# A change to a kernel

A Trainium2 kernel in Tile. Each change is traced through the code before it is run; then its result is given, and at the end why.

## The inputs

From the reference program:

~~~python
kernel_name = 'mk_adaln_d1_jaxref_r4_f4c4b8'
_drawn_inputs = setup_inputs
def setup_inputs(seed: int=0):
    np.random.seed(seed)
    _w = jnp.asarray
    def _L0_attn_setup():
        import jax, jax.numpy as jnp
        import numpy as np
        B, N, D_IN, D_OUT, H = (2, 512, 256, 256, 16)
        HEAD_DIM = D_OUT // H
        key = jax.random.key(seed)
        ks = jax.random.split(key, 8)
        s = 0.02
        return {'x': jax.random.normal(ks[0], (B, N, D_IN), dtype=jnp.float32), 'Wq': jax.random.normal(ks[1], (D_IN, D_OUT), dtype=jnp.float32) * s, 'Wk': jax.random.normal(ks[2], (D_IN, D_OUT), dtype=jnp.float32) * s, 'Wv': jax.random.normal(ks[3], (D_IN, D_OUT), dtype=jnp.float32) * s, 'Wo': jax.random.normal(ks[4], (D_OUT, D_OUT), dtype=jnp.float32) * s, 'bo': jnp.zeros((D_OUT,), dtype=jnp.float32), 'w': jax.random.uniform(ks[5], (H,), dtype=jnp.float32), 'v': jax.random.uniform(ks[6], (H,), dtype=jnp.float32)}
    _L0_attn_in = _L0_attn_setup()
    def _L0_ffn_setup():
        import jax, jax.numpy as jnp
        import numpy as np
        B, S, D = (4, 1024, 256)
        DD = 4 * D
        N_EXPERTS = 8
        CAPACITY = 1.0
        LN_EPS = 1e-05
        key = jax.random.key(seed)
        ks = jax.random.split(key, 8)
        s1 = 1.0 / np.sqrt(D)
        s2 = 1.0 / np.sqrt(DD)
        return {'x': jax.random.normal(ks[0], (B, S, D), jnp.float32), 'gate_w': jax.random.normal(ks[1], (N_EXPERTS, D), jnp.float32) * 0.02, 'ln_w': jnp.ones((D,), jnp.float32), 'ln_b': jnp.zeros((D,), jnp.float32), 'fc1s': jax.random.normal(ks[2], (N_EXPERTS, DD, D), jnp.float32) * s1, 'b1s': jax.random.normal(ks[3], (N_EXPERTS, DD), jnp.float32) * s1, 'fc2s': jax.random.normal(ks[4], (N_EXPERTS, D, DD), jnp.float32) * s2, 'b2s': jax.random.normal(ks[5], (N_EXPERTS, D), jnp.float32) * s2}
    _L0_ffn_in = _L0_ffn_setup()
    _L0_c = _w((lambda *s: np.random.randn(*s).astype(np.float32) * 0.05)(2, 256))
    _L0_wmod = _w((lambda *s: np.random.randn(*s).astype(np.float32) * 0.05)(256, 6 * 256) * 256 ** (-0.5))
    _d = {'L0_attn_x': _L0_attn_in['x'], 'L0_attn_Wq': _L0_attn_in['Wq'], 'L0_attn_Wk': _L0_attn_in['Wk'], 'L0_attn_Wv': _L0_attn_in['Wv'], 'L0_attn_Wo': _L0_attn_in['Wo'], 'L0_attn_bo': _L0_attn_in['bo'], 'L0_attn_w': _L0_attn_in['w'], 'L0_attn_v': _L0_attn_in['v'], 'L0_ffn_gate_w': _L0_ffn_in['gate_w'], 'L0_ffn_ln_w': _L0_ffn_in['ln_w'], 'L0_ffn_ln_b': _L0_ffn_in['ln_b'], 'L0_ffn_fc1s': _L0_ffn_in['fc1s'], 'L0_ffn_b1s': _L0_ffn_in['b1s'], 'L0_ffn_fc2s': _L0_ffn_in['fc2s'], 'L0_ffn_b2s': _L0_ffn_in['b2s'], 'L0_c': _L0_c, 'L0_wmod': _L0_wmod}
    _x0 = _d['L0_attn_x']
    _d['L0_attn_x'] = jax.random.normal(jax.random.fold_in(jax.random.key(seed), 1), (2, 2048, 256), dtype=_x0.dtype)
    del _x0
    return _d
def setup_inputs(seed=0):
    import zlib
    import numpy as np
    out = dict(_drawn_inputs(seed))
    spreads = {'L0_attn_bo': (0.0, 0.322), 'L0_ffn_ln_w': (1.0, 0.6), 'L0_ffn_ln_b': (0.0, 2.0)}
    factors = {'L0_attn_Wq': 8.0,
     'L0_attn_Wk': 8.0,
     'L0_attn_Wv': 8.0,
     'L0_attn_Wo': 8.0,
     'L0_attn_w': 8.0,
     'L0_attn_v': 8.0,
     'L0_ffn_b1s': 49.429,
     'L0_ffn_b2s': 64.0}
    for name, (base, spread) in spreads.items():
        noise = np.random.default_rng([zlib.crc32(name.encode()), seed]).standard_normal(out[name].shape)
        drawn = base * np.exp(spread * noise) if base else spread * noise
        out[name] = jnp.asarray(drawn.astype(out[name].dtype))
    for name, factor in factors.items():
        out[name] = (out[name] * factor).astype(out[name].dtype)
    return out
~~~

## The kernel

This version passes the check below. Parts that the changes do not touch are left out, as marked.

~~~python
from contextlib import ExitStack
import concourse.bass as bass
import concourse.tile as tile
from concourse import mybir
from concourse.bass import ds, ts
from concourse.masks import make_identity
from concourse._compat import with_exitstack
FP = mybir.dt.float32
BF = mybir.dt.bfloat16
HP = mybir.dt.float16
I32 = mybir.dt.int32
AF = mybir.ActivationFunctionType
ALU = mybir.AluOpType
AX = mybir.AxisListType
PSUM = bass.MemoryType.PSUM
DRAM = bass.MemoryType.DRAM
P = 128
B = 2
N = 2048
# ... lines 20 to 27 stand in the diff
DC = D // P
E = 8
DF = 4 * D
FC = DF // P
# ... lines 32 to 37 stand in the diff
FAR = 1024.0
def bcast_rows(row: bass.AP, n: int) -> bass.AP:
    return row.rearrange("(o d) -> o d", o=1).broadcast_to([n, row.shape[0]])
def backwards(t: bass.AP, first: int, n: int) -> bass.AP:
    return bass.AP(tensor=t.tensor, offset=t.offset + first, ap=[list(t.ap[0]), [-1, n]])
def col(v: bass.AP) -> bass.AP:
    return v.rearrange("(h o) -> h o", o=1)
@with_exitstack
def adaln_block_kernel(
    ctx: ExitStack,
    tc: tile.TileContext,
    x: bass.AP,
    wq: bass.AP,
    wk: bass.AP,
    wv: bass.AP,
    wo: bass.AP,
    bo: bass.AP,
    rw: bass.AP,
    rv: bass.AP,
    gate_wT: bass.AP,
    ln_w: bass.AP,
    ln_b: bass.AP,
    fc1T: bass.AP,
    b1T: bass.AP,
    fc2T: bass.AP,
    b2: bass.AP,
    cT: bass.AP,
    wmod: bass.AP,
    out: bass.AP,
):
    nc = tc.nc
    xr = x.rearrange("b n d -> (b n) d")
    outr = out.rearrange("b n d -> (b n) d")
    cst = ctx.enter_context(tc.tile_pool(name="cst", bufs=1))
# ... lines 72 to 81 stand in the diff
    nc.scalar.dma_start(out=lnw_sb, in_=ln_w.rearrange("(c p) -> p c", p=P))
    lnb_sb = cst.tile([P, DC], FP, name="lnb_sb")
    nc.scalar.dma_start(out=lnb_sb, in_=ln_b.rearrange("(c p) -> p c", p=P))
    modr = cst.tile([P, B, 4, D], FP, name="modr")
    modc = cst.tile([P, 2, DC, B], FP, name="modc")
    gabo = cst.tile([P, B, D], FP, name="gabo")
# ... lines 88 to 134 stand in the diff
                nc.tensor.matmul(
                    pc[:, m, :], lhsT=wm[:, k, ts(m, P)], rhs=cs[:, k, :],
                    start=(k == 0), stop=(k == DC - 1),
                )
        nc.vector.tensor_copy(modc[:, 0, :, :], pc[:, 0:DC, :])
        nc.vector.tensor_scalar(modc[:, 1, :, :], pc[:, DC : 2 * DC, :], 1.0, None, ALU.add)
        for b in range(B):
            csr = mp.tile([P, DC, P], FP, name=f"csr_{b}", tag="csr", bufs=2)
            for k in range(DC):
                nc.vector.tensor_scalar(csr[:, k, :], ones_f, cs[:, k, b : b + 1], None, ALU.mult)
            for half in range(2):
                pr = ps_m.tile([P, 512], FP, name=f"pr_{b}_{half}", tag="pr")
                for k in range(DC):
                    nc.tensor.matmul(
# ... lines 149 to 158 stand in the diff
                nc.vector.tensor_scalar(sgn, g, 0.0, 2.0, ALU.is_ge, ALU.mult)
# ... lines 160 to 384 stand in the diff
    wp = ctx.enter_context(tc.tile_pool(name="wp", bufs=2))
    fp = ctx.enter_context(tc.tile_pool(name="fp", bufs=2))
    ps_r = ctx.enter_context(tc.tile_pool(name="ps_r", bufs=2, space=PSUM))
    ps_t = ctx.enter_context(tc.tile_pool(name="ps_t", bufs=2, space=PSUM))
    ps_h = ctx.enter_context(tc.tile_pool(name="ps_h", bufs=2, space=PSUM))
    ps_o = ctx.enter_context(tc.tile_pool(name="ps_o", bufs=2, space=PSUM))
    def weights(e: int):
        w1 = wp.tile([P, DC, DF], FP, name=f"w1_{e}", tag="w1")
        nc.sync.dma_start(out=w1, in_=fc1T[e].rearrange("(c p) f -> p c f", p=P))
        w2 = wp.tile([P, FC, D], FP, name=f"w2_{e}", tag="w2")
        nc.sync.dma_start(out=w2, in_=fc2T[e].rearrange("(c p) d -> p c d", p=P))
        b2b = wp.tile([P, D], FP, name=f"b2b_{e}", tag="b2b")
        nc.sync.dma_start(out=b2b, in_=bcast_rows(b2[e], P))
        return w1, w2, b2b
    b1_sb = rt.tile([P, E * FC], FP, name="b1_sb")
    nc.sync.dma_start(out=b1_sb, in_=b1T)
    red = rt.tile([P, NT], FP, name="red")
    nc.vector.tensor_reduce(red, logits, AX.X, ALU.max)
    score = rt.tile([P, NT, E], FP, name="score")
    nc.vector.tensor_tensor(
        score, logits, red.rearrange("p (t o) -> p t o", o=1).broadcast_to([P, NT, E]), ALU.subtract
    )
    nc.scalar.activation(score, score, AF.Exp)
    nc.vector.tensor_reduce(red, score, AX.X, ALU.add)
    nc.vector.reciprocal(red, red)
    nc.vector.tensor_tensor(
        score, score, red.rearrange("p (t o) -> p t o", o=1).broadcast_to([P, NT, E]), ALU.mult
    )
    nc.sync.dma_start(
        out=z_d[:, D:ZW].rearrange("(t p) e -> p t e", p=P), in_=score
    )
    sc_e = rt.tile([P, E, NT], FP, name="sc_e")
    nc.vector.tensor_copy(sc_e, score.rearrange("p t e -> p e t"))
    thr = rt.tile([P, E], I32, name="thr0", tag="thr", bufs=2)
    nc.vector.memset(thr, 0)
    for bit in range(29, -1, -1):
        cand = small.tile([P, E], I32, name=f"cand_{bit}", tag="cand")
        nc.vector.tensor_scalar(cand, thr, 1 << bit, None, ALU.bitwise_or)
        ge = small.tile([P, E, NT], FP, name=f"ge_{bit}", tag="ge")
        nc.vector.tensor_tensor(
            ge,
            sc_e,
            cand.bitcast(FP).rearrange("p (e o) -> p e o", o=1).broadcast_to([P, E, NT]),
            ALU.is_ge,
        )
        cnt = small.tile([P, E], FP, name=f"cnt_{bit}", tag="cnt")
        nc.vector.tensor_reduce(cnt, ge, AX.X, ALU.add)
        pcnt = ps_r.tile([P, E], FP, name=f"pcnt_{bit}", tag="r")
        nc.tensor.matmul(pcnt, lhsT=ones_f, rhs=cnt, start=True, stop=True)
        inc = small.tile([P, E], I32, name=f"inc_{bit}", tag="inc")
        nc.vector.tensor_scalar(inc, pcnt, float(CAP), float(1 << bit), ALU.is_ge, ALU.mult)
        nthr = rt.tile([P, E], I32, name=f"thr_{bit}", tag="thr", bufs=2)
        nc.vector.tensor_tensor(nthr, thr, inc, ALU.bitwise_or)
        thr = nthr
    SEG = 2 * E
    strict = rt.tile([P, P], BF, name="strict")
    nc.gpsimd.memset(strict, 1.0)
    nc.gpsimd.affine_select(
        out=strict, in_=strict, pattern=[[1, P]], compare_op=ALU.is_gt, fill=0.0, base=0,
        channel_multiplier=-1,
    )
    ones_b = rt.tile([P, P], BF, name="ones_b")
    nc.vector.memset(ones_b, 1.0)
    seg = rt.tile([P, SEG, NT], FP, name="seg")
    nc.vector.memset(seg, 1.0)
    nc.vector.memset(seg[:, :, 0:1], 0.0)
    iota_s = rt.tile([P, CAP], HP, name="iota_s")
    nc.gpsimd.iota(
        iota_s, pattern=[[1, CAP]], base=0, channel_multiplier=0,
        allow_small_or_imprecise_dtypes=True,
    )
    tok = rt.tile([P, NT, 2], BF, name="tok")
    nc.gpsimd.iota(
        tok[:, :, 0], pattern=[[1, NT]], base=0, channel_multiplier=0,
        allow_small_or_imprecise_dtypes=True,
    )
    nc.gpsimd.iota(
        tok[:, :, 1], pattern=[[0, NT]], base=0, channel_multiplier=1,
        allow_small_or_imprecise_dtypes=True,
    )
    thr_b = thr.bitcast(FP).rearrange("p (e o) -> p e o", o=1).broadcast_to([P, E, NT])
    hit = rt.tile([P, 2, E, NT], BF, name="hit")
# ... lines 467 to 469 left out
    p_in = ps_r.tile([P, SEG * NT], FP, name="p_in", tag="r")
    nc.tensor.matmul(p_in, lhsT=strict, rhs=hit_f, start=True, stop=True)
    p_all = ps_r.tile([P, SEG * NT], FP, name="p_all", tag="r")
    nc.tensor.matmul(p_all, lhsT=ones_b, rhs=hit_f, start=True, stop=True)
    run = rt.tile([P, SEG, NT], FP, name="run")
    run_f = run.rearrange("p s t -> p (s t)")
    nc.vector.tensor_tensor_scan(
        run_f, seg.rearrange("p s t -> p (s t)"), p_all, 0.0, ALU.mult, ALU.add
    )
    above = rt.tile([P, E, 1], FP, name="above")
    nc.vector.tensor_copy(above, run[:, 0:E, NT - 1 : NT])
    pos = rt.tile([P, 2, E, NT], FP, name="pos")
    pos_f = pos.rearrange("p k e t -> p (k e t)")
    nc.vector.tensor_tensor(pos_f, run_f, p_all, ALU.subtract)
    nc.vector.tensor_tensor(pos_f, pos_f, p_in, ALU.add)
    nc.vector.tensor_tensor(pos[:, 1], pos[:, 1], above.broadcast_to([P, E, NT]), ALU.add)
    take = rt.tile([P, E, NT], FP, name="take")
# ... lines 487 to 489 left out
    slot = rt.tile([P, E, NT], FP, name="slot")
# ... lines 491 to 525 left out
    def expert(e: int, picked, w1, w2, b2b):
        idx, second, zs = picked
        yT = fp.tile([P, DC, CAP], FP, name=f"yT_{e}", tag="yT")
        for f in range(DC):
            tr = ps_t.tile([P, NS, P], FP, name=f"trf_{e}_{f}", tag="t")
# ... lines 531 to 536 left out
        hT = fp.tile([P, FC, CAP], FP, name=f"hT_{e}", tag="hT")
# ... lines 538 to 547 left out
        for s in range(NS):
# ... lines 549 to 552 left out
            gate = fp.tile([P, D], FP, name=f"gate_{e}_{s}", tag="gate")
# ... lines 554 to 557 left out
            po = ps_o.tile([P, D], FP, name=f"pof_{e}_{s}", tag="o")
            for f in range(FC):
                nc.tensor.matmul(
                    po, lhsT=hT[:, f, ts(s, P)], rhs=w2[:, f, :],
# ... lines 562 to 586 left out
def kernel(**inputs):
# ... lines 588 to 612 left out
    for name, a in laid.items():
        a = np.ascontiguousarray(a)
        arrays[f"in_{name}_dram"] = a
        args.append(
            nc.dram_tensor(f"in_{name}_dram", a.shape, mybir.dt.from_np(a.dtype), kind="ExternalInput").ap()
        )
    args.append(nc.dram_tensor("out_0_dram", (B, N, D), FP, kind="ExternalOutput").ap())
# ... lines 620 to 623 left out
~~~

## The check

Each version is built for the chip and then run in the instruction-level simulator with its race detector on. The run must end, and the outputs must be finite and agree with the reference within bounds. A version can fail by a data race, a semaphore race, a deadlock, NaN or inf, wrong values, a read of memory that it has not written, or a refusal by the build. The simulator fills memory that was never written with NaN and refuses most reads of bytes that still belong to an earlier tile. Tile gives a tile its slot at its first write; tiles of one tag take their slots in the order in which the code first writes them, while other ready work may be reordered; a deadlock over slots is found when the kernel is built.

## Change 1, to the kernel above

~~~diff
--- before.py
+++ after.py
@@ -20,8 +20,9 @@
 D = 256
 H = 16
 HD = D // H
-G = 4
-NG = H // G
+RG = 4
+HG = 2
+VW = HD + 1
 NQ = N // P
 NT = B * NQ
 NTOK = B * N
@@ -32,6 +33,8 @@
 CAP = NTOK // E
 NS = CAP // P
 EPS = 1e-5
+TR = 64
+TH = P // TR
 RW = N + P
 ZW = D + E
 MASKED = -3.0e38
@@ -72,10 +75,15 @@
     dram = ctx.enter_context(tc.tile_pool(name="dram", bufs=1, space=DRAM))
     rhat_d = dram.tile([H, RW], FP, name="rhat_d")
     z_d = dram.tile([NTOK, ZW], FP, name="z_d")
+    q_d = [[dram.tile([P, 512], FP, name=f"q_d_{b}_{i}") for i in range(HG * 4)] for b in range(B)]
+    k_d = [[dram.tile([P, 512], FP, name=f"k_d_{b}_{i}") for i in range(HG * 4)] for b in range(B)]
+    v_d = [[dram.tile([H, 512, VW], FP, name=f"v_d_{b}_{i}") for i in range(4)] for b in range(B)]
     ident = cst.tile([P, P], FP, name="ident")
     make_identity(nc, ident)
     ones_f = cst.tile([P, P], FP, name="ones_f")
     nc.vector.memset(ones_f, 1.0)
+    mhalf = cst.tile([P, 1], FP, name="mhalf")
+    nc.vector.memset(mhalf, -0.5)
     gw_sb = cst.tile([P, DC, E], FP, name="gw_sb")
     nc.scalar.dma_start(out=gw_sb, in_=gate_wT.rearrange("(c p) e -> p c e", p=P))
     lnw_sb = cst.tile([P, DC], FP, name="lnw_sb")
@@ -88,47 +96,69 @@
     logits = cst.tile([P, NT, E], FP, name="logits")
     actx = ctx.enter_context(ExitStack())
     aw = actx.enter_context(tc.tile_pool(name="aw", bufs=1))
-    wq_sb = aw.tile([P, DC, NG * P], FP, name="wq_sb")
-    wk_sb = aw.tile([P, DC, NG * P], FP, name="wk_sb")
-    wv_sb = aw.tile([P, DC, NG * P], FP, name="wv_sb")
-    wo_sb = aw.tile([P, B, NG, D], FP, name="wo_sb")
-    def rstd_of(dst: bass.AP, var: bass.AP):
-        nc.vector.tensor_scalar(dst, var, EPS, None, ALU.add)
-        nc.scalar.activation(dst, dst, AF.Sqrt)
-        nc.vector.reciprocal(dst, dst)
-    nc.scalar.dma_start(out=wq_sb, in_=wq.rearrange("(c p) f -> p c f", p=P))
-    nc.scalar.dma_start(out=wk_sb, in_=wk.rearrange("(c p) f -> p c f", p=P))
-    nc.scalar.dma_start(out=wv_sb, in_=wv.rearrange("(c p) f -> p c f", p=P))
-    mv1 = aw.tile([P, NT, 2], FP, name="mv1")
-    rs1 = aw.tile([P, NT], FP, name="rs1")
-    with tc.tile_pool(name="xs", bufs=3) as xs:
-        for c in range(NT // 4):
-            xt = xs.tile([P, 4, D], FP, name=f"xs_{c}", tag="xs")
-            nc.sync.dma_start(
-                out=xt, in_=xr[ds(c * 512, 512), :].rearrange("(c p) d -> p c d", p=P)
-            )
-            for k in range(4):
-                st = xs.tile([P, 6], FP, name=f"st1_{c}_{k}", tag="st")
-                nc.vector.bn_stats(st, xt[:, k, :])
-                nc.vector.bn_aggr(mv1[:, 4 * c + k, :], st)
-        rstd_of(rs1, mv1[:, :, 1])
+    wq_sb = aw.tile([P, DC, D], FP, name="wq_sb")
+    wk_sb = aw.tile([P, DC, D], FP, name="wk_sb")
+    wv_sb = aw.tile([P, DC, D], FP, name="wv_sb")
+    wo_sb = aw.tile([P, B, HG, D], FP, name="wo_sb")
+    for w, w_sb in ((wq, wq_sb), (wk, wk_sb), (wv, wv_sb)):
+        for c in range(DC):
+            nc.scalar.dma_start(
+                out=w_sb[:, c, :].rearrange("p (h f) -> p h f", f=HD),
+                in_=w[ts(c, P), :].rearrange("p (h f) -> p h f", f=32)[:, :, 0:HD],
+            )
     with tc.tile_pool(name="mod", bufs=1) as mp, tc.tile_pool(
         name="ps_m", bufs=2, space=PSUM
     ) as ps_m:
+        ct = mp.tile([P, DC, B], FP, name="ct")
+        nc.sync.dma_start(out=ct, in_=cT.rearrange("(c p) b -> p c b", p=P))
+        vw = mp.tile([P, 2], FP, name="vw")
+        for h in range(H):
+            for i, s in ((0, rv), (1, rw)):
+                nc.sync.dma_start(out=vw[ts(h, P // H), i : i + 1], in_=bcast_rows(s[h : h + 1], P // H))
         wm = mp.tile([P, DC, 6 * D], FP, name="wm")
         nc.sync.dma_start(out=wm, in_=wmod.rearrange("(c p) f -> p c f", p=P))
-        ct = mp.tile([P, DC, B], FP, name="ct")
-        nc.sync.dma_start(out=ct, in_=cT.rearrange("(c p) b -> p c b", p=P))
-        wor = mp.tile([P, NG, D], FP, name="wor")
-        nc.scalar.dma_start(out=wor, in_=wo.rearrange("(g p) f -> p g f", p=P))
+        wor = mp.tile([P, HG, D], FP, name="wor")
+        for h in range(H):
+            nc.scalar.dma_start(out=wor[ts(h % 8, HD), h // 8, :], in_=wo[ds(32 * h, HD), :])
         bob = mp.tile([P, D], FP, name="bob")
-        nc.sync.dma_start(out=bob, in_=bcast_rows(bo, P))
+        nc.scalar.dma_start(out=bob, in_=bcast_rows(bo, P))
         sg = mp.tile([P, DC, B], FP, name="sg")
         nc.scalar.activation(sg, ct, AF.Exp, scale=-1.0)
         nc.vector.tensor_scalar(sg, sg, 1.0, None, ALU.add)
         nc.vector.reciprocal(sg, sg)
         cs = mp.tile([P, DC, B], FP, name="cs")
         nc.vector.tensor_tensor(cs, ct, sg, ALU.mult)
+        RC = N * H // P
+        negw = mp.tile([P, 1], FP, name="negw")
+        nc.vector.tensor_scalar(negw, vw[:, 1:2], -1.0, None, ALU.mult)
+        ev = mp.tile([P, 1], FP, name="ev")
+        nc.scalar.activation(ev, vw[:, 0:1], AF.Exp)
+        nc.vector.tensor_scalar(ev, ev, 1.0, None, ALU.add)
+        row = mp.tile([P, 1], I32, name="row")
+        nc.gpsimd.iota(row, pattern=[[0, 1]], base=0, channel_multiplier=1)
+        nc.vector.tensor_scalar(row, row, P // H - 1, None, ALU.bitwise_and)
+        first = mp.tile([P, 1], FP, name="first")
+        nc.vector.tensor_copy(first, row)
+        nc.vector.tensor_scalar(first, first, float(RC), None, ALU.mult)
+        dist = mp.tile([P, RC], FP, name="dist")
+        nc.gpsimd.iota(
+            dist, pattern=[[1, RC]], base=0, channel_multiplier=0,
+            allow_small_or_imprecise_dtypes=True,
+        )
+        nc.vector.tensor_scalar(dist, dist, first, None, ALU.add)
+        rd = mp.tile([P, RC], FP, name="rd")
+        nc.scalar.activation(rd, dist, AF.Exp, bias=vw[:, 0:1], scale=negw)
+        nc.vector.tensor_scalar(rd, rd, 1.0, None, ALU.add)
+        nc.vector.reciprocal(rd, rd)
+        nc.vector.tensor_scalar(rd, rd, ev, 1.0 / float(HD) ** 0.5, ALU.mult, ALU.mult)
+        none = mp.tile([H, P - 1], FP, name="none")
+        nc.vector.memset(none, 0.0)
+        nc.sync.dma_start(out=rhat_d[:, 0 : P - 1], in_=none)
+        for h in range(H):
+            r = rhat_d[h, P - 1 : P - 1 + N]
+            nc.sync.dma_start(
+                out=r.rearrange("(c t) -> c t", t=RC), in_=rd[ts(h, P // H), :]
+            )
         pc = ps_m.tile([P, 2 * DC, B], FP, name="pc", tag="pc", bufs=1)
         for m in range(2 * DC):
             for k in range(DC):
@@ -149,10 +179,10 @@
                         pr, lhsT=csr[:, k, :], rhs=wm[:, k, ds(2 * D + half * 512, 512)],
                         start=(k == 0), stop=(k == DC - 1),
                     )
-                nc.vector.tensor_copy(
+                nc.scalar.copy(
                     modr[:, b, 2 * half : 2 * half + 2, :].rearrange("p s d -> p (s d)"), pr
                 )
-            nc.vector.tensor_scalar(modr[:, b, 2, :], modr[:, b, 2, :], 1.0, None, ALU.add)
+            nc.gpsimd.tensor_scalar(modr[:, b, 2, :], modr[:, b, 2, :], 1.0, None, ALU.add)
             for s in (0, 3):
                 g = modr[:, b, s, :]
                 sgn = mp.tile([P, D], FP, name=f"sgn_{b}_{s}", tag="sgn", bufs=2)
@@ -160,225 +190,414 @@
                 nc.vector.scalar_tensor_tensor(g, g, -1.0, g, ALU.mult, ALU.max)
                 nc.vector.tensor_scalar(g, g, 0.25, None, ALU.max)
                 nc.vector.scalar_tensor_tensor(g, sgn, 1.0, g, ALU.subtract, ALU.mult)
-            nc.vector.tensor_tensor(gabo[:, b, :], modr[:, b, 0, :], bob, ALU.mult)
-            for g in range(NG):
+            nc.gpsimd.tensor_tensor(gabo[:, b, :], modr[:, b, 0, :], bob, ALU.mult)
+            for g in range(HG):
                 nc.gpsimd.tensor_tensor(
                     wo_sb[:, b, g, :], wor[:, g, :], modr[:, b, 0, :], ALU.mult
                 )
-        vw = mp.tile([H, 2], FP, name="vw")
-        nc.sync.dma_start(out=vw[:, 0:1], in_=col(rv))
-        nc.sync.dma_start(out=vw[:, 1:2], in_=col(rw))
-        negw = mp.tile([H, 1], FP, name="negw")
-        nc.vector.tensor_scalar(negw, vw[:, 1:2], -1.0, None, ALU.mult)
-        ev = mp.tile([H, 1], FP, name="ev")
-        nc.scalar.activation(ev, vw[:, 0:1], AF.Exp)
-        nc.vector.tensor_scalar(ev, ev, 1.0, None, ALU.add)
-        dist = mp.tile([H, N], FP, name="dist")
-        nc.gpsimd.iota(
-            dist, pattern=[[1, N]], base=0, channel_multiplier=0,
-            allow_small_or_imprecise_dtypes=True,
-        )
-        rh = mp.tile([H, RW], FP, name="rh")
-        nc.vector.memset(rh, 0.0)
-        rd = rh[:, P - 1 : P - 1 + N]
-        nc.scalar.activation(rd, dist, AF.Exp, bias=vw[:, 0:1], scale=negw)
-        nc.vector.tensor_scalar(rd, rd, 1.0, None, ALU.add)
-        nc.vector.reciprocal(rd, rd)
-        nc.vector.tensor_scalar(
-            rd, rd, ev, 1.0 / float(HD) ** 0.5, ALU.mult, ALU.mult
-        )
-        nc.sync.dma_start(out=rhat_d, in_=rh)
     xin = actx.enter_context(tc.tile_pool(name="xin", bufs=2))
     stat = actx.enter_context(tc.tile_pool(name="stat", bufs=2))
-    hTp = actx.enter_context(tc.tile_pool(name="hTp", bufs=1))
-    qkv = actx.enter_context(tc.tile_pool(name="qkv", bufs=5))
-    tabp = actx.enter_context(tc.tile_pool(name="tabp", bufs=5))
-    sp = actx.enter_context(tc.tile_pool(name="sp", bufs=6))
-    ptp = actx.enter_context(tc.tile_pool(name="ptp", bufs=3))
-    x1p = actx.enter_context(tc.tile_pool(name="x1p", bufs=1))
+    hTp = actx.enter_context(tc.tile_pool(name="hTp", bufs=2))
+    ev_p = actx.enter_context(tc.tile_pool(name="ev_p", bufs=3))
+    krp = actx.enter_context(tc.tile_pool(name="krp", bufs=2))
+    qrp = actx.enter_context(tc.tile_pool(name="qrp", bufs=2))
+    vhp = actx.enter_context(tc.tile_pool(name="vhp", bufs=3))
+    tabp = actx.enter_context(tc.tile_pool(name="tabp", bufs=2))
+    sp = actx.enter_context(tc.tile_pool(name="sp", bufs=3))
+    PTB = 6
+    ptp = actx.enter_context(tc.tile_pool(name="ptp", bufs=PTB))
+    avp = actx.enter_context(tc.tile_pool(name="avp", bufs=2))
+    cxp = actx.enter_context(tc.tile_pool(name="cxp", bufs=1))
     ep = actx.enter_context(tc.tile_pool(name="ep", bufs=2))
-    ps_sc = actx.enter_context(tc.tile_pool(name="ps_sc", bufs=4, space=PSUM))
+    ps_sc = actx.enter_context(tc.tile_pool(name="ps_sc", bufs=1, space=PSUM))
     ps_tr = actx.enter_context(tc.tile_pool(name="ps_tr", bufs=2, space=PSUM))
-    ps_av = actx.enter_context(tc.tile_pool(name="ps_av", bufs=1, space=PSUM))
-    ps_po = actx.enter_context(tc.tile_pool(name="ps_po", bufs=1, space=PSUM))
-    def ln1_apply(b: int):
-        hT = hTp.tile([P, DC, N], FP, name=f"hT_{b}", tag="hT")
-        for c in range(NQ // 4):
-            trs = [
-                ps_tr.tile([P, 4, P], FP, name=f"tr1_{b}_{c}_{f}", tag="tr") for f in range(DC)
-            ]
+    ps_av = actx.enter_context(tc.tile_pool(name="ps_av", bufs=2, space=PSUM))
+    def rstd_of(dst: bass.AP, var: bass.AP, name: str):
+        v = stat.tile(list(dst.shape), FP, name=f"rv_{name}", tag="rv")
+        t = stat.tile(list(dst.shape), FP, name=f"rt_{name}", tag="rt")
+        r = stat.tile(list(dst.shape), FP, name=f"rr_{name}", tag="rr")
+        nc.gpsimd.tensor_scalar(v, var, EPS, None, ALU.add)
+        nc.gpsimd.tensor_tensor(r, v, mhalf.broadcast_to(list(dst.shape)), ALU.pow)
+        nc.gpsimd.tensor_tensor(t, r, r, ALU.mult)
+        nc.gpsimd.tensor_tensor(t, t, v, ALU.mult)
+        nc.gpsimd.tensor_scalar(t, t, -0.5, 1.5, ALU.mult, ALU.add)
+        nc.gpsimd.tensor_tensor(dst, r, t, ALU.mult)
+    def prologue(b: int, c: int):
+        u = f"{b}_{c}"
+        s = {}
+        def load():
+            s["x"] = xin.tile([P, 4, D], FP, name=f"xt_{u}", tag="xt")
+            nc.sync.dma_start(
+                out=s["x"], in_=xr[ds(b * N + c * 512, 512), :].rearrange("(k p) d -> p k d", p=P)
+            )
+        def stats():
+            s["mv"] = stat.tile([P, 4, 2], FP, name=f"mv1_{u}", tag="mv1")
+            s["rs"] = stat.tile([P, 4], FP, name=f"rs1_{u}", tag="rs1")
             for k in range(4):
-                t = b * NQ + 4 * c + k
-                xt = xin.tile([P, D], FP, name=f"xt_{t}", tag="xt", bufs=4)
-                nc.sync.dma_start(out=xt, in_=xr[ts(t, P), :])
+                st = stat.tile([P, 6], FP, name=f"st1_{u}_{k}", tag="st")
+                nc.vector.bn_stats(st, s["x"][:, k, :])
+                nc.vector.bn_aggr(s["mv"][:, k, :], st)
+            rstd_of(s["rs"], s["mv"][:, :, 1], f"1_{u}")
+        def apply():
+            for k in range(4):
                 nc.vector.tensor_scalar(
-                    xt, xt, mv1[:, t, 0:1], rs1[:, t : t + 1], ALU.subtract, ALU.mult
-                )
-                for f in range(DC):
-                    nc.tensor.transpose(trs[f][:, k, :], xt[:, ts(f, P)], ident)
-            for f in range(DC):
-                nc.vector.tensor_scalar(
-                    hT[:, f, ts(c, 512)],
-                    trs[f].rearrange("p c t -> p (c t)"),
-                    modc[:, 1, f, b : b + 1],
-                    modc[:, 0, f, b : b + 1],
-                    ALU.mult,
-                    ALU.add,
-                )
-        return hT
-    def project(b: int, g: int, hT):
-        qs, ks, vs = [], [], []
-        for c in range(N // 512):
-            for w_sb, tag, dst in ((wq_sb, "q", qs), (wk_sb, "k", ks)):
-                pp = ps_sc.tile([P, 512], FP, name=f"p{tag}_{b}_{g}_{c}", tag="sc")
+                    s["x"][:, k, :], s["x"][:, k, :], s["mv"][:, k, 0:1], s["rs"][:, k : k + 1],
+                    ALU.subtract, ALU.mult,
+                )
+            s["hT"] = hTp.tile([P, DC, 512], FP, name=f"hT_{u}", tag="hT")
+        def turn(f: int):
+            tr = ps_tr.tile([P, 4, P], FP, name=f"tr1_{u}_{f}", tag="tr")
+            for k in range(4):
+                nc.tensor.transpose(tr[:, k, :], s["x"][:, k, ts(f, P)], ident)
+            nc.scalar.activation(
+                s["hT"][:, f, :], tr.rearrange("p c t -> p (c t)"), AF.Identity,
+                bias=modc[:, 0, f, b : b + 1], scale=modc[:, 1, f, b : b + 1],
+            )
+        def qk(g: int, w_sb, dst, tag: str):
+            pp = ps_tr.tile([P, 512], FP, name=f"p{tag}_{u}_{g}", tag="tr")
+            for k in range(DC):
+                nc.tensor.matmul(
+                    pp, lhsT=w_sb[:, k, ts(g, P)], rhs=s["hT"][:, k, :],
+                    start=(k == 0), stop=(k == DC - 1),
+                )
+            t = ev_p.tile([P, 512], FP, name=f"{tag}_{u}_{g}", tag="qk", bufs=2)
+            nc.scalar.copy(t, pp)
+            nc.sync.dma_start(out=dst[b][g * 4 + c], in_=t)
+        def val(k2: int):
+            pv = ps_tr.tile([P, 2, D], FP, name=f"pv_{u}_{k2}", tag="tr")
+            for i in range(2):
                 for k in range(DC):
                     nc.tensor.matmul(
-                        pp, lhsT=w_sb[:, k, ts(g, P)], rhs=hT[:, k, ts(c, 512)],
+                        pv[:, i, :], lhsT=s["hT"][:, k, ts(2 * k2 + i, P)], rhs=wv_sb[:, k, :],
                         start=(k == 0), stop=(k == DC - 1),
                     )
-                t = qkv.tile([P, 512], FP, name=f"{tag}_{b}_{g}_{c}", tag=tag)
-                nc.scalar.copy(t, pp)
-                dst.append(t)
-            pv = ps_sc.tile([P, 4, P], FP, name=f"pv_{b}_{g}_{c}", tag="sc")
-            for k4 in range(4):
-                for k in range(DC):
-                    nc.tensor.matmul(
-                        pv[:, k4, :],
-                        lhsT=hT[:, k, ts(4 * c + k4, P)],
-                        rhs=wv_sb[:, k, ts(g, P)],
-                        start=(k == 0), stop=(k == DC - 1),
-                    )
-            vt = qkv.tile([P, 4, P], FP, name=f"v_{b}_{g}_{c}", tag="v")
-            nc.scalar.copy(vt, pv)
-            vs.append(vt)
-        return qs, ks, vs
-    def table(b: int, h: int):
+            vt = ev_p.tile([P, 2, H, VW], FP, name=f"vt_{u}_{k2}", tag="vt", bufs=2)
+            nc.gpsimd.memset(vt[:, :, :, HD:VW], 1.0)
+            nc.scalar.copy(vt[:, :, :, 0:HD], pv.rearrange("p k (h f) -> p k h f", f=HD))
+            for i in range(2):
+                nc.sync.dma_start(
+                    out=v_d[b][c][:, ts(2 * k2 + i, P), :].rearrange("h p f -> p h f"),
+                    in_=vt[:, i, :, :],
+                )
+        work = [load, stats, apply]
+        work += [lambda f=f: turn(f) for f in range(DC)]
+        for g in range(HG):
+            work.append(lambda g=g: qk(g, wq_sb, q_d, "q"))
+            work.append(lambda g=g: qk(g, wk_sb, k_d, "k"))
+        work += [lambda k2=k2: val(k2) for k2 in range(2)]
+        return work
+    def head_inputs(b: int, h: int):
+        g, i = h // 8, h % 8
+        kr = krp.tile([P, N], FP, name=f"kr_{b}_{h}", tag="kr")
+        qr = qrp.tile([P, N], FP, name=f"qr_{b}_{h}", tag="qr")
+        for c in range(4):
+            for r in range(RG):
+                nc.sync.dma_start(
+                    out=kr[ds(32 * r, HD), ts(c, 512)], in_=k_d[b][g * 4 + c][ts(i, HD), :]
+                )
+                nc.sync.dma_start(
+                    out=qr[ds(32 * r, HD), ts(c, 512)], in_=q_d[b][g * 4 + c][ts(i, HD), :]
+                )
         tb = tabp.tile([P, N], FP, name=f"tb_{b}_{h}", tag="tab")
-        r = rhat_d[h, :]
-        src = bass.AP(tensor=r.tensor, offset=r.offset, ap=[[1, P], [1, N]])
-        nc.sync.dma_start(out=tb, in_=src)
-        return tb
-    def attend(b: int, g: int, q: int, qs, ks, vs, tabs, x1):
-        n = (q + 1) * P
-        u = f"{b}_{g}_{q}"
-        ss = [sp.tile([P, N], FP, name=f"s_{u}_{j}", tag="s") for j in range(G)]
-        nm = stat.tile([P, G], FP, name=f"nm_{u}", tag="nm", bufs=3)
-        sm = stat.tile([P, G], FP, name=f"sm_{u}", tag="sm", bufs=3)
-        for c in range((n + 511) // 512):
-            w = min(512, n - 512 * c)
-            for j in range(G):
-                sc = ps_sc.tile([P, 512], FP, name=f"sc_{u}_{j}_{c}", tag="sc")
+        row = rhat_d[h, :]
+        nc.sync.dma_start(
+            out=tb, in_=bass.AP(tensor=row.tensor, offset=row.offset, ap=[[1, P], [1, N]])
+        )
+        vh = vhp.tile([P, NQ * VW + 16], FP, name=f"vh_{b}_{h}", tag="vh")
+        nc.gpsimd.memset(vh[:, NQ * VW :], 0.0)
+        for c in range(4):
+            nc.sync.dma_start(
+                out=vh[:, ds(4 * c * VW, 4 * VW)].rearrange("p (k f) -> p k f", f=VW),
+                in_=v_d[b][c][h].rearrange("(k p) f -> p k f", p=P),
+            )
+        return kr, qr, tb, vh
+    def epilogue(b: int, g: int, cx, last: bool):
+        u = f"{b}_{g}"
+        s = {}
+        _, sb, cb1, gb = (modr[:, b, i, :] for i in range(4))
+        tt = nc.vector.tensor_tensor if last else nc.gpsimd.tensor_tensor
+        def load():
+            s["x1"] = ep.tile([P, 4, D], FP, name=f"x1_{u}", tag="x1")
+            nc.sync.dma_start(
+                out=s["x1"], in_=xr[ds(b * N + g * 512, 512), :].rearrange("(k p) d -> p k d", p=P)
+            )
+            for k in range(4):
+                nc.gpsimd.tensor_tensor(s["x1"][:, k, :], s["x1"][:, k, :], gabo[:, b, :], ALU.add)
+            s["mv2"] = stat.tile([P, 4, 2], FP, name=f"mv2_{u}", tag="mv2")
+            s["mv3"] = stat.tile([P, 4, 2], FP, name=f"mv3_{u}", tag="mv3")
+            s["rs2"] = stat.tile([P, 4], FP, name=f"rs2_{u}", tag="rs2")
+            s["rs3"] = stat.tile([P, 4], FP, name=f"rs3_{u}", tag="rs3")
+            s["h2"] = ep.tile([P, 4, D], FP, name=f"h2_{u}", tag="h2", bufs=1)
+        def turn(k: int):
+            tr = ps_tr.tile([P, HG, P], FP, name=f"trc_{u}_{k}", tag="tr")
+            for f in range(HG):
+                nc.tensor.transpose(tr[:, f, :], cx[:, 4 * g + k, ts(f, P)], ident)
+            s["cT"] = ep.tile([P, HG, P], FP, name=f"cT_{u}_{k}", tag="cT")
+            nc.scalar.copy(s["cT"], tr)
+        def project(k: int):
+            po = ps_tr.tile([P, D], FP, name=f"po_{u}_{k}", tag="tr")
+            for f in range(HG):
                 nc.tensor.matmul(
-                    sc[:, :w],
-                    lhsT=qs[q // 4][32 * j : 32 * j + HD, ts(q % 4, P)],
-                    rhs=ks[c][32 * j : 32 * j + HD, :w],
-                    start=True, stop=True,
-                )
-                nc.vector.scalar_tensor_tensor(
-                    ss[j][:, ds(512 * c, w)], sc[:, :w], 0.0,
-                    backwards(tabs[j], n - 1 - 512 * c, w), ALU.max, ALU.mult,
-                )
-        for j in range(G):
-            s = ss[j]
-            nc.vector.tensor_reduce(nm[:, j : j + 1], s[:, :n], AX.X, ALU.max, negate=True)
-            nc.gpsimd.affine_select(
-                out=s[:, ts(q, P)], in_=s[:, ts(q, P)], pattern=[[-1, P]],
-                compare_op=ALU.is_ge, fill=MASKED, base=0, channel_multiplier=1,
-            )
-            nc.scalar.activation(
-                s[:, :n], s[:, :n], AF.Exp, bias=nm[:, j : j + 1], accum_out=sm[:, j : j + 1]
-            )
-        av = ps_av.tile([P, P], FP, name=f"av_{u}", tag="av")
-        for j in range(G):
-            for k0 in range(0, q + 1, 4):
-                kn = min(4, q + 1 - k0)
-                tr = ps_tr.tile([P, 4, P], FP, name=f"tr_{u}_{j}_{k0}", tag="tr")
-                for k in range(kn):
-                    nc.tensor.transpose(tr[:, k, :], ss[j][:, ts(k0 + k, P)], ident)
-                pt = ptp.tile([P, 4, P], FP, name=f"pt_{u}_{j}_{k0}", tag="pt")
-                nc.scalar.copy(pt[:, :kn, :], tr[:, :kn, :])
-                for k in range(kn):
-                    nc.tensor.matmul(
-                        av[ts(j, 32), :],
-                        lhsT=vs[k0 // 4][:, k, ts(j, 32)],
-                        rhs=pt[:, k, :],
-                        start=(k0 + k == 0), stop=(k0 + k == q),
-                    )
-        rc = stat.tile([P, G], FP, name=f"rc_{u}", tag="rc", bufs=3)
-        nc.vector.reciprocal(rc, sm)
-        rx = ep.tile([P, G, 32], FP, name=f"rx_{u}", tag="rx")
-        nc.gpsimd.tensor_copy(
-            rx, rc.rearrange("p (j o) -> p j o", o=1).broadcast_to([P, G, 32])
-        )
-        trr = ps_tr.tile([P, 4, P], FP, name=f"trr_{u}", tag="tr")
-        nc.tensor.transpose(trr[:, 0, :], rx.rearrange("p j o -> p (j o)"), ident)
-        rT = ep.tile([P, P], FP, name=f"rT_{u}", tag="rT")
-        nc.scalar.copy(rT, trr[:, 0, :])
-        cT_sb = ep.tile([P, P], FP, name=f"cT_{u}", tag="cTu")
-        nc.vector.tensor_tensor(cT_sb, av, rT, ALU.mult)
-        po = ps_po.tile([P, D], FP, name=f"po_{u}", tag="po")
-        nc.tensor.matmul(po, lhsT=cT_sb, rhs=wo_sb[:, b, g, :], start=True, stop=True)
-        nc.vector.tensor_tensor(x1[:, q, :], po, x1[:, q, :], ALU.add)
-    def epilogue(b: int, x1, mv):
-        _, sb, cb1, gb = (modr[:, b, s, :] for s in range(4))
-        rs = stat.tile([P, NQ], FP, name=f"rs2_{b}", tag="rs2")
-        rstd_of(rs, mv[:, :, 1])
-        halves = [
-            sp.tile([P, NQ // 2, D], FP, name=f"h2_{b}_{i}", tag="s") for i in range(2)
-        ]
-        h2s = [halves[t // (NQ // 2)][:, t % (NQ // 2), :] for t in range(NQ)]
-        mv3 = stat.tile([P, NQ, 2], FP, name=f"mv3_{b}", tag="mv3")
-        pg = ps_av.tile([P, NQ, E], FP, name=f"pg_{b}", tag="av")
-        for t in range(NQ):
-            h2 = h2s[t]
+                    po, lhsT=s["cT"][:, f, :], rhs=wo_sb[:, b, f, :],
+                    start=(f == 0), stop=(f == HG - 1),
+                )
+            x1 = s["x1"][:, k, :]
+            nc.vector.tensor_tensor(x1, po, x1, ALU.add)
+            st = stat.tile([P, 6], FP, name=f"st2_{u}_{k}", tag="st")
+            nc.vector.bn_stats(st, x1)
+            nc.vector.bn_aggr(s["mv2"][:, k, :], st)
+            if k == 3:
+                rstd_of(s["rs2"], s["mv2"][:, :, 1], f"2_{u}")
+        def modulate(k: int):
+            x1, h2 = s["x1"][:, k, :], s["h2"][:, k, :]
             nc.vector.tensor_scalar(
-                h2, x1[:, t, :], mv[:, t, 0:1], rs[:, t : t + 1], ALU.subtract, ALU.mult
-            )
-            nc.vector.tensor_tensor(h2, h2, cb1, ALU.mult)
-            nc.vector.tensor_tensor(h2, h2, sb, ALU.add)
-            base = ep.tile([P, D], FP, name=f"base_{b}_{t}", tag="row", bufs=4)
+                h2, x1, s["mv2"][:, k, 0:1], s["rs2"][:, k : k + 1], ALU.subtract, ALU.mult
+            )
+            tt(h2, h2, cb1, ALU.mult)
+            tt(h2, h2, sb, ALU.add)
+            base = ep.tile([P, D], FP, name=f"base_{u}_{k}", tag="row", bufs=3)
             nc.gpsimd.tensor_tensor(base, h2, gb, ALU.mult)
-            nc.gpsimd.tensor_tensor(base, base, x1[:, t, :], ALU.add)
-            nc.sync.dma_start(out=outr[ds(b * N + t * P, P), :], in_=base)
-            st = stat.tile([P, 6], FP, name=f"st3_{b}_{t}", tag="st")
+            nc.gpsimd.tensor_tensor(base, base, x1, ALU.add)
+            nc.sync.dma_start(out=outr[ds(b * N + (4 * g + k) * P, P), :], in_=base)
+        def score(k: int):
+            h2 = s["h2"][:, k, :]
+            st = stat.tile([P, 6], FP, name=f"st3_{u}_{k}", tag="st")
             nc.vector.bn_stats(st, h2)
-            nc.vector.bn_aggr(mv3[:, t, :], st)
-            tr = ps_tr.tile([P, 4, P], FP, name=f"trg_{b}_{t}", tag="tr")
+            nc.vector.bn_aggr(s["mv3"][:, k, :], st)
+            tr = ps_tr.tile([P, DC, P], FP, name=f"trg_{u}_{k}", tag="tr")
             for f in range(DC):
                 nc.tensor.transpose(tr[:, f, :], h2[:, ts(f, P)], ident)
-            hT2 = ep.tile([P, DC, P], FP, name=f"hT2_{b}_{t}", tag="hT2")
-            nc.scalar.copy(hT2, tr[:, :DC, :])
+            s["hT2"] = ep.tile([P, DC, P], FP, name=f"hT2_{u}_{k}", tag="cT")
+            nc.scalar.copy(s["hT2"], tr)
+        def gate(k: int):
+            pg = ps_tr.tile([P, E], FP, name=f"pg_{u}_{k}", tag="tr")
             for f in range(DC):
                 nc.tensor.matmul(
-                    pg[:, t, :], lhsT=hT2[:, f, :], rhs=gw_sb[:, f, :],
+                    pg, lhsT=s["hT2"][:, f, :], rhs=gw_sb[:, f, :],
                     start=(f == 0), stop=(f == DC - 1),
                 )
-        nc.vector.tensor_copy(logits[:, ts(b, NQ), :], pg)
-        rs3 = stat.tile([P, NQ], FP, name=f"rs3_{b}", tag="rs3")
-        rstd_of(rs3, mv3[:, :, 1])
-        for t in range(NQ):
-            z = ep.tile([P, D], FP, name=f"z_{b}_{t}", tag="row", bufs=4)
+            nc.scalar.copy(logits[:, b * NQ + 4 * g + k, :], pg)
+            if k == 3:
+                rstd_of(s["rs3"], s["mv3"][:, :, 1], f"3_{u}")
+        def rows(k: int):
+            z = ep.tile([P, D], FP, name=f"z_{u}_{k}", tag="row", bufs=3)
             nc.vector.tensor_scalar(
-                z, h2s[t], mv3[:, t, 0:1], rs3[:, t : t + 1], ALU.subtract, ALU.mult
-            )
-            nc.sync.dma_start(out=z_d[ds(b * N + t * P, P), 0:D], in_=z)
-    for b in range(B):
-        hT = ln1_apply(b)
-        x1 = x1p.tile([P, NQ, D], FP, name=f"x1_{b}", tag="x1")
-        nc.sync.dma_start(out=x1, in_=x[b].rearrange("(t p) d -> p t d", p=P))
-        for t in range(NQ):
-            nc.gpsimd.tensor_tensor(x1[:, t, :], x1[:, t, :], gabo[:, b, :], ALU.add)
-        mv = stat.tile([P, NQ, 2], FP, name=f"mv2_{b}", tag="mv2")
-        for g in range(NG):
-            qs, ks, vs = project(b, g, hT)
-            tabs = [table(b, G * g + j) for j in range(G)]
-            for q in range(NQ):
-                attend(b, g, q, qs, ks, vs, tabs, x1)
-                if g == NG - 1:
-                    st = stat.tile([P, 6], FP, name=f"st2_{b}_{q}", tag="st")
-                    nc.vector.bn_stats(st, x1[:, q, :])
-                    nc.vector.bn_aggr(mv[:, q, :], st)
-        epilogue(b, x1, mv)
+                z, s["h2"][:, k, :], s["mv3"][:, k, 0:1], s["rs3"][:, k : k + 1],
+                ALU.subtract, ALU.mult,
+            )
+            nc.sync.dma_start(out=z_d[ds(b * N + (4 * g + k) * P, P), 0:D], in_=z)
+        work = [load]
+        for k in range(4):
+            work += [lambda k=k: turn(k), lambda k=k: project(k)]
+        work += [lambda k=k: modulate(k) for k in range(4)]
+        for k in range(4):
+            work += [lambda k=k: score(k), lambda k=k: gate(k)]
+        work += [lambda k=k: rows(k) for k in range(4)]
+        return work
+    PACKS = [[0, 1, 2, 3], [4, 5], [6, 7]] + [[q] for q in range(8, NQ)]
+    units = [(b, h, qs) for b in range(B) for h in range(H) for qs in PACKS]
+    TB = 4 * TH
+    inputs = {}
+    ctxs = {}
+    groups = {}
+    sums = {}
+    queues = [[] for _ in range(RG)]
+    order = []
+    live = []
+    rounds = []
+    closing = []
+    fillers = []
+    def scores(i: int):
+        b, h, qs = units[i]
+        kr, qr, tb, _ = inputs[b, h]
+        sc = ps_sc.tile([P, RG, 512], FP, name=f"sc_{i}", tag="sc")
+        s = sp.tile([P, N], FP, name=f"s_{i}", tag="s")
+        m = stat.tile([P, 4], FP, name=f"m_{i}", tag="m", bufs=3)
+        at, spans = 0, []
+        for q in qs:
+            w = P * (q + 1) // RG
+            for r in range(RG):
+                nc.tensor.matmul(
+                    sc[:, r, ds(at, w)],
+                    lhsT=qr[ds(32 * r, HD), ts(q, P)],
+                    rhs=kr[ds(32 * r, HD), ts(r, w)],
+                    start=True, stop=True,
+                )
+            spans.append((q, at, w))
+            at += w
+        for j, (q, at, w) in enumerate(spans):
+            n = RG * w
+            rev = bass.AP(
+                tensor=tb.tensor, offset=tb.offset + n - 1, ap=[list(tb.ap[0]), [-w, RG], [-1, w]]
+            )
+            nc.vector.tensor_tensor_reduce(
+                out=s[:, ds(RG * at, n)].rearrange("p (r w) -> p r w", w=w),
+                in0=sc[:, :, ds(at, w)], in1=rev, scale=1.0, scalar=0.0,
+                op0=ALU.mult, op1=ALU.max, accum_out=m[:, j : j + 1],
+            )
+        for j, (q, at, w) in enumerate(spans):
+            n = RG * w
+            nc.vector.tensor_scalar(
+                s[:, ds(RG * at, n)], s[:, ds(RG * at, n)], 0.0, m[:, j : j + 1],
+                ALU.max, ALU.subtract,
+            )
+            diag = s[:, ds(RG * at + n - P, P)]
+            nc.gpsimd.affine_select(
+                out=diag, in_=diag, pattern=[[-1, P]],
+                compare_op=ALU.is_ge, fill=MASKED, base=0, channel_multiplier=1,
+            )
+        blocks = [(q, kt) for q in qs for kt in range(q + 1)]
+        pt = {}
+        for k0 in range(0, len(blocks), TB):
+            rounds.append((i, s, pt, blocks, k0, min(TB, len(blocks) - k0)))
+    def turn_round():
+        i, s, pt, blocks, k0, kn = rounds.pop(0)
+        b, h, qs = units[i]
+        if k0 == 0:
+            while len(live) >= PTB - 1:
+                products(4)
+            pt["t"] = ptp.tile([P, 16, P], FP, name=f"pt_{i}", tag="pt")
+            pt["left"] = len(blocks)
+            live.append(pt)
+        trs = [
+            ps_tr.tile([P, TB, TR], FP, name=f"tr_{i}_{k0}_{a}", tag="tr") for a in range(TH)
+        ]
+        for k in range(kn):
+            for a in range(TH):
+                nc.tensor.transpose(
+                    trs[a][:, k, :], s[ts(a, TR), ts(k0 + k, P)], ident[ts(a, TR), ts(a, TR)]
+                )
+        for a in range(TH):
+            nc.scalar.activation(
+                pt["t"][:, ds(k0, kn), ts(a, TR)], trs[a][:, :kn, :], AF.Exp
+            )
+        for k in range(k0, k0 + kn):
+            q, kt = blocks[k]
+            g = q // 4
+            if (b, h, g) not in groups:
+                groups[b, h, g] = dict(left=sum(4 * g + j + 1 for j in range(4)), id=(b, h, g))
+                order.append(groups[b, h, g])
+            j = q % 4 if h % 2 == 0 else 3 - q % 4
+            queues[j].append((groups[b, h, g], q, kt, pt, k))
+    def products(n: int, full: bool = False):
+        done = 0
+        while done < n:
+            ok = [j for j in range(RG) if queues[j] and queues[j][0][0] in order[:2]]
+            if not ok or (full and len(ok) < RG):
+                break
+            for j in ok:
+                grp, q, kt, pt, k = queues[j].pop(0)
+                b, h, g = grp["id"]
+                if "av" not in grp:
+                    grp["av"] = ps_av.tile([P, 2, P], FP, name=f"av_{b}_{h}_{g}", tag="av")
+                vh = inputs[b, h][3]
+                nc.tensor.matmul(
+                    grp["av"][ds(32 * j, 32), 0, :],
+                    lhsT=vh[:, ds(kt * VW, 32)], rhs=pt["t"][:, k, :],
+                    start=(kt == 0), stop=(kt == q),
+                )
+                done += 1
+                pt["left"] -= 1
+                if pt["left"] == 0:
+                    live.remove(pt)
+                grp["left"] -= 1
+                if grp["left"] == 0:
+                    order.remove(grp)
+                    closing.append([grp, 0])
+        return done
+    def close_groups():
+        for c in list(closing):
+            grp, stage = c
+            b, h, g = grp["id"]
+            u = f"{b}_{h}_{g}"
+            if stage == 0:
+                grp["sb"] = avp.tile([P, P], FP, name=f"avs_{u}", tag="avs")
+                nc.scalar.copy(grp["sb"], grp["av"][:, 0, :])
+            elif stage == 1:
+                nc.tensor.transpose(grp["av"][:, 1, :], grp["sb"], ident)
+                if (b, h) not in sums:
+                    sums[b, h] = [avp.tile([P, NQ, VW], FP, name=f"cs_{b}_{h}", tag="cs"), 0]
+                cs = sums[b, h][0]
+                nc.scalar.copy(
+                    cs[:, ts(g, 4), :],
+                    grp["av"][:, 1, :].rearrange("p (j f) -> p j f", f=32)[:, :, 0:VW],
+                )
+                sums[b, h][1] += 1
+            else:
+                closing.remove(c)
+                if sums[b, h][1] < 4 and h < H - 1:
+                    continue
+                if h == 0:
+                    ctxs[b] = cxp.tile([P, NQ, D], FP, name=f"ctx_{b}", tag="ctx")
+                gs = [g] if h == H - 1 else range(4)
+                cs = sums[b, h][0]
+                if h < H - 1:
+                    if sums[b, h][1] > 4:
+                        continue
+                    sums[b, h][1] = 5
+                rc = avp.tile([P, NQ], FP, name=f"rc_{u}", tag="rc")
+                g0, gn = gs[0], len(gs)
+                nc.vector.reciprocal(
+                    rc[:, 0 : 4 * gn].rearrange("p (q o) -> p q o", o=1),
+                    cs[:, ds(4 * g0, 4 * gn), HD:VW],
+                )
+                o = ctxs[b][:, ds(4 * g0, 4 * gn), ts(h, HD)].rearrange("p (g j) f -> p g j f", j=4)
+                if h % 2:
+                    o = bass.AP(
+                        tensor=o.tensor, offset=o.offset + 3 * D,
+                        ap=[list(o.ap[0]), list(o.ap[1]), [-D, 4], list(o.ap[3])],
+                    )
+                nc.vector.tensor_tensor(
+                    o, cs[:, ds(4 * g0, 4 * gn), 0:HD].rearrange("p (g j) f -> p g j f", j=4),
+                    rc[:, 0 : 4 * gn].rearrange("p (g j o) -> p g j o", j=4, o=1)
+                    .broadcast_to([P, gn, 4, HD]),
+                    ALU.mult,
+                )
+                if h == H - 1:
+                    fillers.extend(epilogue(b, g, ctxs[b], b == B - 1))
+                continue
+            c[1] += 1
+    ENG = mybir.EngineType
+    with tc.manual_schedule(engines={ENG.PE, ENG.DVE, ENG.Activation, ENG.Pool}):
+        ahead = [prologue(0, c) for c in range(4)]
+        for w in ahead[0][:1] + ahead[1][:1]:
+            w()
+        for c in range(4):
+            if c + 2 < 4:
+                pass
+            for w in ahead[c][1 if c < 2 else 0 :]:
+                w()
+        for c in range(4):
+            fillers.extend(prologue(1, c))
+        inputs[0, 0] = head_inputs(0, 0)
+        inputs[0, 1] = head_inputs(0, 1)
+        i = 0
+        while i < len(units) or rounds or any(queues) or closing or fillers:
+            held = len(rounds)
+            if i < len(units):
+                b, h, qs = units[i]
+                scores(i)
+                nb = sum(q + 1 for q in qs)
+                if qs == [4, 5]:
+                    nh = b * H + h + 1
+                    if 1 < nh < B * H:
+                        inputs[divmod(nh, H)] = head_inputs(*divmod(nh, H))
+            else:
+                nb = 16
+            close_groups()
+            new = len(rounds) - held
+            n_old = held // 2 if i < len(units) else held
+            n_now = held - (len([r for r in rounds[:held] if r[0] == i - 1]) // 2) if i < len(units) else held
+            first = min(1, n_now)
+            for k in range(n_now):
+                turn_round()
+                products(-(-nb // max(1, n_now)), full=i < len(units))
+            if n_now == 0:
+                products(nb, full=i < len(units))
+            for _ in range(1 if i < len(units) else 4):
+                if fillers:
+                    fillers.pop(0)()
+            i += 1
     actx.close()
     rt = ctx.enter_context(tc.tile_pool(name="rt", bufs=1))
     small = ctx.enter_context(tc.tile_pool(name="small", bufs=2))
~~~

### Trace

1. Hunks in order.
   - Constants: `G`/`NG` go; `RG=4`, `HG=2`, `VW=17`, `TR=64` and `TH=2` come.
   - DRAM: tiles `q_d`, `k_d`, `v_d`. `cst`: `mhalf`.
   - `aw`: weights shrink to 256 columns.
   - `mod`: the distance table is spread over 128 partitions and written to `rhat_d` in pieces; some work moves to Pool and ScalarE.
   - Pools: new SBUF pools; `ps_sc` bufs=1, `ps_tr` bufs=2, `ps_av` bufs=2.
   - Body: `prologue`, `head_inputs`, `epilogue`, `scores`, `turn_round`, `products`, `close_groups`, all driven inside `tc.manual_schedule(engines={PE, DVE, Activation, Pool})`.

2. PSUM. `sc` is [128,4,512] fp32, 8 KiB, 4 banks. `tr` takes two banks: [8,64] fp32 is exactly 2 KiB. `av` is [2,128] fp32, 1 KiB padded to a bank, twice. 4+2+2=8, so the space fits.

3. SBUF is large, so bytes per partition:
   - cst 12480, aw 10240: 22720.
   - xin 8192, hTp 8192, ev_p 4096+4352: 47552.
   - krp 16384, qrp 16384, vhp 3456, tabp 16384: 100160.
   - sp 24576, ptp 49152: 173888.
   - avp 3328, cxp 16384, ep 17408: 211008.
   - stat about 736: 211744.

   The Trainium skill (SBUF page) gives about 208 KiB usable, 212992. It fits by about 1.2 KiB. `mod` is closed before these pools open.

4. Is `rhat_d` fully written where it is read? Columns 0..126 come from `none` and 127..2174 from `rd`. The table reads p+t, at most 127+2047=2174. Covered. `first` is (p AND 7)*256, with `RC`=256, so each head's eight partitions give distances 0..2047.

5. Are the `kr`/`qr` rows read all written? Rows 32r..32r+15 are loaded for all four r, and the matmuls read `ds(32 * r, HD)` only. `vh` is read at `ds(kt * VW, 32)`, last end 15*17+32=287, inside 288; the 16-column tail is set by memset. Neither reads unwritten bytes.

6. Score packing. `[0,1,2,3]` takes 32+64+96+128=320 columns per bank, `[4,5]` 352, `[6,7]` 480, q=15 512. Each r has its own bank, so row tiles do not share one. `rev` starts at n-1 and steps -w, -1: lowest index n-1-3w-(w-1)=0. In bounds.

7. `av` lifetime. `products` makes `grp["av"]` on a group's first matmul, at most one per group. `close_groups` runs once per trip, before the products: stage 0 copies `av[:,0,:]`, and stage 1, one trip later, issues `nc.tensor.transpose(grp["av"][:, 1, :], ...)` and reads it back. The tile is therefore held until two trips after its group closes. `order[:2]` counts only unclosed groups; a closed one is already removed by `order.remove(grp)`. Can a third group start while a closed one and an open one both hold the two slots?

8. Round schedule. Blocks per unit are 10, 11, 15, 9, 10, ..., and `TB`=8, so two rounds each. Trip 0: `held`=0, no rounds. Trip 1: `held`=2, `n_now`=2-1=1, u0 round 0. From trip 2, `held`=3 and `n_now`=2: u(i-2) round 1, then u(i-1) round 0.

9. Trip 1 (nb=11). u0 round 0 fills the queues j0..j3 with 1,2,3,2 blocks of g0. One full pass leaves 0,1,2,1; the next breaks on `len(ok) < RG`. Slot 1 is g0's.

10. Trip 2 (nb=15, 8 per call). u0 round 1: j3 becomes 3; j0 is empty, so no product. u1 round 0 puts 5 of g1 in j0 and 3 in j1. Two passes. j0 issues g1, so slot 2 is g1's. Left: j0 3, j1 2 (g1), j2 0, j3 1 (g0).

11. Trip 3 (nb=9, 5 per call). u1 round 1: j1 becomes 5; j2 is empty, no product. u2 round 0 puts 7 in j2 and 1 in j3. Pass 1 pops the last g0 block. Its count is 4 in trip 1, 5 in trip 2 and 1 now, ten in all, so `left`=0 and g0 goes to `closing` at stage 0. Done=4<5, so pass 2 leaves j0 1, j1 3, j2 5, j3 0.

12. Trip 4 (nb=10, 5 per call). `close_groups` runs only stage 0 for g0: the copy to `avs`. u2 round 1 gives j3 7; one pass empties j0, then break. u3 round 0 adds 8 blocks of q=8, group g2, to j0; `order` is [g1, g2]. All four queues are eligible: j0 g2, j1 to j3 g1. The pass pops j0 first and writes `av_0_0_2`.

13. At that write g1 is open with 7+8=15 blocks and more still waiting in j1..j3, so it holds one slot. g0 holds the other: its transpose into `av[:, 1, :]` is issued only in trip 5's `close_groups`. Tag "av" has `bufs=2`, so the third tile needs g0's release. The release depends on all accessors, among them a TensorE transpose that the code writes after the g2 matmul.

14. Could the transpose go ahead of that matmul? An ordinary schedule might move ready work. Here the loop is inside `manual_schedule` with `ENG.PE` in the set, taken to keep TensorE's order as written. The Trainium skill has TensorE matmuls start in program order, only weight loads being pulled ahead. The waiting g2 matmul then blocks the transpose that would free its slot. Trip 5 cannot rescue it. A cycle follows.

15. Other places, briefly. `while len(live) >= PTB - 1` calls `products(4)` without `full`; `live` has about three entries by trip 4, so it is not yet entered. `tr` tiles are filled and emptied inside one function. `sc` with one buffer is read by DVE before the next scores. The 64-row transposes use `ident[ts(a, TR), ts(a, TR)]` on matching partitions.

16. Weighing. Space, table bounds and PSUM groups close. The slot cycle on "av" arises in the fifth trip on fixed counts that depend on no timing, and it is met at build. The only reservation is whether the scheduling context may reorder TensorE. The forecast is a deadlock over the `ps_av` slots.

Verdict before the run: it deadlocks (chance of passing: 14 in 100).

### Result

The version deadlocked.

~~~text
DeadlockException: Deadlock detected!
Tile tb_0_2_1608 (needed by I-1609, InstDMACopy from kernel.py::303) is waiting for a slot of tag 'tab' of pool 'tabp' (bufs=2); all of that tag's slots are held by tb_0_0_731, tb_0_1_773.
Tile x1_0_2_16635 (needed by I-16636, InstDMACopy from kernel.py::321) is waiting for a slot of tag 'x1' of pool 'ep' (bufs=2); all of that tag's slots are held by x1_0_0_12847, x1_0_1_14730.
Tile kr_0_2_1574 (needed by I-1576, InstDMACopy from kernel.py::295) is waiting for a slot of tag 'kr' of pool 'krp' (bufs=2); all of that tag's slots are held by kr_0_0_697, kr_0_1_739.
Tile qr_0_2_1575 (needed by I-1577, InstDMACopy from kernel.py::298) is waiting for a slot of tag 'qr' of pool 'qrp' (bufs=2); all of that tag's slots are held by qr_0_0_698, qr_0_1_740.
Tile xt_1_2_2383 (needed by I-2384, InstDMACopy from kernel.py::230) is waiting for a slot of tag 'xt' of pool 'xin' (bufs=2); all of that tag's slots are held by xt_1_0_820, xt_1_1_1551.
Tile av_0_0_2_1070 (needed by I-1071, InstMatmult from kernel.py::494) is waiting for a slot of tag 'av' of pool 'ps_av' (bufs=2); all of that tag's slots are held by av_0_0_0_864, av_0_0_1_942.
If the tiles on a line above must be live at the same time, raise bufs= for their tag or give some of them another tag.
  line 839, in kernel: with tile.TileContext(nc) as tc:
~~~

## Trying a fix

Steps 12 to 14 found it: I-1071, writing `av_0_0_2_1070`, needs `av_0_0_0_864` or `av_0_0_1_942` released. Copying at closure and transposing into `ps_tr` supplies that without a ninth bank. Same slip: `ctx_1` with `bufs=1` precedes queued reads of `ctx_0`; draining `fillers` cures it.

~~~diff
--- before.py
+++ after.py
@@ -504,4 +504,6 @@
                 if grp["left"] == 0:
                     order.remove(grp)
+                    grp["sb"] = avp.tile([P, P], FP, name=f"avs_{b}_{h}_{g}", tag="avs")
+                    nc.scalar.copy(grp["sb"], grp["av"][:, 0, :])
                     closing.append([grp, 0])
         return done
@@ -512,8 +514,6 @@
             u = f"{b}_{h}_{g}"
             if stage == 0:
-                grp["sb"] = avp.tile([P, P], FP, name=f"avs_{u}", tag="avs")
-                nc.scalar.copy(grp["sb"], grp["av"][:, 0, :])
-            elif stage == 1:
-                nc.tensor.transpose(grp["av"][:, 1, :], grp["sb"], ident)
+                tr = ps_tr.tile([P, P], FP, name=f"trv_{u}", tag="tr")
+                nc.tensor.transpose(tr, grp["sb"], ident)
                 if (b, h) not in sums:
                     sums[b, h] = [avp.tile([P, NQ, VW], FP, name=f"cs_{b}_{h}", tag="cs"), 0]
@@ -521,5 +521,5 @@
                 nc.scalar.copy(
                     cs[:, ts(g, 4), :],
-                    grp["av"][:, 1, :].rearrange("p (j f) -> p j f", f=32)[:, :, 0:VW],
+                    tr.rearrange("p (j f) -> p j f", f=32)[:, :, 0:VW],
                 )
                 sums[b, h][1] += 1
@@ -529,4 +529,6 @@
                     continue
                 if h == 0:
+                    while b > 0 and fillers:
+                        fillers.pop(0)()
                     ctxs[b] = cxp.tile([P, NQ, D], FP, name=f"ctx_{b}", tag="ctx")
                 gs = [g] if h == H - 1 else range(4)
~~~

At most two groups of `order[:2]` hold an open `av`, and a closed one's last read is now written before a third can open. The new `tr` tile is filled and emptied in one stage, and at most two `avs` copies should wait per trip. Space totals stay. The drain writes every `ctx_0` read before `ctx_1`. What remains is a fault that the build has not yet reached, in values or in a race. Chance of passing: 72 in 100.

The patched version passed the check.

The pass confirms that copying at closure frees the "av" slot, so the patch cures the fault for the check; the patched version was not run on a chip. The drain of `fillers` before `ctx_1` rests on a count and was not tested alone. It gives up the one-filler-per-trip spread for the items still queued when `ctx_1` is made. The second half of the [P, 2, P] `av` tile is now unused and could go.

## Why change 1 failed

Tile frees a slot only after every accessor of its tile. Under a fixed engine order, a tile's first write therefore deadlocks when an accessor of the tile whose slot it needs can run only after work that stands at or behind that write. Before the change, `attend` filled `av` and read it into `cT_sb` before the next call, so even one buffer sufficed. That `manual_schedule` holds TensorE to the written order is inferred; the message does not name the transpose.

The same rule bears on `ctx`, by count and not by a run. One epilogue has 25 items, four have 100, and the loop runs one per trip. The second batch's head 0 has 11 units, so its first write of `ctx_1` would be written before the last group's `turn` items read `ctx_0`.

On a chip. The build stops while the instructions are being ordered, so no program exists and nothing reaches a chip.

The trace in hindsight. Steps 7 to 14 decided it: the slots, the trip counts and the late transpose fit the message. Step 13 is false in "7+8=15 blocks and more still waiting": at that write 14 of group 1's 26 blocks are issued and 12 wait, 2 in j1, 4 in j2 and 6 in j3. The finding does not depend on it. The queue counts of steps 9 to 12 and the byte total of step 3 recount correctly. Step 14 rested on a guess, that `manual_schedule` keeps TensorE's order; the result and the pass of the patched version fit it. The trace did not examine the single `ctx` slot across the two batches.

To carry over. When work is software-pipelined under a fixed engine order, list every accessor of a rotating tile and check that each is written before the instruction that needs its slot, or can run without that instruction and anything held behind it, counting open and closing groups and queued work together.
